# A change to a kernel

A Trainium2 kernel in Tile for eight cores. Each change is traced through the code before it is run; then its result is given, and at the end why.

## The inputs

From the reference program:

~~~python
kernel_name = 'mk_early_fusion_d1_tok_img768_r4_15b259'
~~~

The reference program's inputs, by name, type and shape, before any split over the cores:

~~~text
x: bfloat16 [32, 224, 224, 3]
txt: bfloat16 [32, 77, 192]
L0_tok_W: bfloat16 [192, 768]
L0_tok_b: bfloat16 [192]
L0_tok_cls_token: bfloat16 [1, 1, 192]
L0_tok_pos_embed: bfloat16 [1, 197, 192]
L0_attn_Wq: bfloat16 [192, 192]
L0_attn_bq: bfloat16 [192]
L0_attn_Wk: bfloat16 [192, 192]
L0_attn_bk: bfloat16 [192]
L0_attn_Wv: bfloat16 [192, 192]
L0_attn_bv: bfloat16 [192]
L0_attn_Wo: bfloat16 [192, 192]
L0_attn_bo: bfloat16 [192]
L0_ffn_Wsc: bfloat16 [192, 4]
L0_ffn_bsc: bfloat16 [4]
L0_ffn_W1c: bfloat16 [4, 192, 768]
L0_ffn_b1c: bfloat16 [4, 768]
L0_ffn_W2c: bfloat16 [4, 768, 192]
L0_ffn_b2c: bfloat16 [4, 192]
L0_ffn_Wsu: bfloat16 [192, 4]
L0_ffn_bsu: bfloat16 [4]
L0_ffn_W1u: bfloat16 [4, 192, 768]
L0_ffn_b1u: bfloat16 [4, 768]
L0_ffn_W2u: bfloat16 [4, 768, 192]
L0_ffn_b2u: bfloat16 [4, 192]
~~~

## The kernel

This version passes the check below. Parts that the changes do not touch are left out, as marked.

~~~python
import numpy as np
import ml_dtypes
import concourse.bass as bass
from concourse import mybir
F32 = mybir.dt.float32
BF = mybir.dt.bfloat16
U16 = mybir.dt.uint16
I32 = mybir.dt.int32
ALU = mybir.AluOpType
ACTF = mybir.ActivationFunctionType
AX = mybir.AxisListType
NB = 4
S = 274
NT = NB * S
TT = 9
TW = TT * 128
D = 192
F = 768
CAP = 2192
NS = 1536
def input_shard_spec():
    return {
        "x": (("core_a", "core_b", "hbm"), None, None, None),
        "txt": (("core_a", "core_b", "hbm"), None, None),
    }
def _tables():
    bf = ml_dtypes.bfloat16
    r = np.arange(128)
    h4, half, j = r // 32, (r % 32) // 16, r % 16
    cs = np.zeros((128, 3, S), np.float32)
    s = np.arange(S, dtype=np.float32)
    for g in range(3):
        d = 64 * g + 16 * h4 + j
        inv = (1.0 / (np.float32(10000.0) ** ((d // 2).astype(np.float32) * 2.0 / D))).astype(np.float32)
# ... lines 35 to 40 stand in the diff
        ind[1, S * b] = 1.0
        ind[0, S * b + 1 : S * b + 197] = 1.0
    valid = np.zeros((128, TT), np.float32)
    valid[:] = ((np.arange(TT)[None, :] * 128 + r[:, None]) < NT).astype(np.float32)
    tb = np.zeros((128, 264), np.float32)
    tb[:, 0:128] = r[:, None] < r[None, :]
    tb[:, 128:256] = r[:, None] % 16 == r[None, :] % 16
    tb[:, 256:264] = r[:, None] // 16 == np.arange(8)[None, :]
    tf = np.zeros((128, 192), np.float32)
    tf[:, 0:96] = 16 * np.arange(96)
    tf[:, 96:112] = np.arange(16) - 7.5
    tf[:, 112:121] = 128 * np.arange(9) - 2
    tf[:, 121:133] = np.arange(12)
    tf[:, 133] = r
    tf[:, 134] = r - 64
    tf[:, 136:154] = np.repeat(128 * (np.arange(9) - 9), 2)
    tf[:, 154:163] = (1 - valid) * 1536 - 7.5
# ... lines 58 to 65 stand in the diff
    )
def kernel(tc, ins, outs):
# ... lines 68 to 76 stand in the diff
    tf_d = nc.inline_tensor(tf_np, name="tf_tab")
    with tc.sbuf_pool(name="const", bufs=1) as cp, tc.sbuf_pool(name="work", bufs=3) as wp, tc.psum_pool(
# ... lines 79 to 187 stand in the diff
                    )
                pv = ps[:].rearrange("p w (b h e) -> p e b h w", b=NB, e=2)
                for e in range(2):
                    dst = (
                        XT[:, 2 * th + e, 0:NT]
# ... lines 193 to 227 stand in the diff
                    z[:], lhsT=XT[:, s, 128 * t : 128 * t + 128], rhs=ws[:, s, :], start=(s == 0), stop=False
# ... lines 229 to 390 stand in the diff
        nc.vector.tensor_tensor(
            out=df[:], in0=lg[:, :, 0, :], in1=mx[:, :, 0:1].broadcast_to([128, TT, 4]), op=ALU.subtract
        )
        nc.scalar.activation(out=df[:], in_=df[:], func=ACTF.Exp)
        mxb = mx[:].unsqueeze(3).broadcast_to([128, TT, 2, 4])
        eq = cp.tile([128, TT, 2, 4], F32, name="eq")
        nc.vector.tensor_tensor(out=eq[:], in0=lg[:], in1=mxb, op=ALU.is_equal)
        oh = cp.tile([128, TT, 2, 4], BF, name="oh")
        cm = cp.tile([128, TT, 2], F32, name="cm")
        nc.vector.tensor_copy(out=oh[:, :, :, 0], in_=eq[:, :, :, 0])
        nc.vector.tensor_tensor(out=oh[:, :, :, 1], in0=eq[:, :, :, 1], in1=eq[:, :, :, 0], op=ALU.is_gt)
        nc.vector.tensor_tensor(out=cm[:], in0=eq[:, :, :, 1], in1=eq[:, :, :, 0], op=ALU.max)
        nc.vector.tensor_tensor(out=oh[:, :, :, 2], in0=eq[:, :, :, 2], in1=cm[:], op=ALU.is_gt)
        nc.vector.tensor_tensor(out=cm[:], in0=cm[:], in1=eq[:, :, :, 2], op=ALU.max)
# ... lines 405 to 407 left out
        nc.vector.tensor_tensor(out=oh8, in0=oh8, in1=valid.unsqueeze(2).broadcast_to([128, TT, 8]), op=ALU.mult)
        pc = cp.tile([128, TT], F32, name="pc")
        nc.vector.tensor_reduce(out=pc[:], in_=df[:], axis=AX.X, op=ALU.add)
# ... lines 411 to 413 left out
        nc.vector.tensor_tensor(
            out=v4[:], in0=ohc, in1=pc[:].unsqueeze(1).broadcast_to([128, 4, TT]), op=ALU.mult
# ... lines 416 to 418 left out
        hs = [cp.tile([128, NS, 2], BF, name=f"hs{l}", tag=("tB", "tC")[l], bufs=1) for l in range(2)]
# ... lines 420 to 422 left out
        with tc.collective(replica_groups=[list(range(8))], shared_outs=[every[:]], sems=1) as cc:
            (recv,) = cc.sems
            cc.remote_dma_broadcast_einops(
                every[:], v4[:].rearrange("p e t -> p (e t)"), remote_sem=recv, repeat="R p f -> S p R f"
            )
            tot = cp.tile([128, 8], BF, name="tot")
            with nc.allow_low_precision(reason="counts up to 9 are exact in bf16"):
                nc.vector.tensor_reduce(out=tot[:], in_=oh72.rearrange("p (t x) -> p x t", x=8), axis=AX.X, op=ALU.add)
            pr = m1([128, 80])
            nc.tensor.matmul(pr[:, 0:72], lhsT=tri, rhs=oh72, start=True, stop=False, skip_group_check=True)
            for j in range(1, TT):
                nc.tensor.matmul(
                    pr[:, 8 * j : 72], lhsT=on128[:], rhs=oh72[:, 0 : 72 - 8 * j], start=False, stop=(j == TT - 1),
                    skip_group_check=True,
                )
            nc.tensor.matmul(pr[:, 72:80], lhsT=on128[:], rhs=tot[:], start=True, stop=True, skip_group_check=True)
            kc = cp.tile([128, 8, 9], BF, name="kc")
            nc.vector.tensor_tensor(
                out=kc[:], in0=pr[:, 72:80].unsqueeze(2).broadcast_to([128, 8, 9]),
                in1=k9.unsqueeze(1).broadcast_to([128, 8, 9]), op=ALU.is_gt,
            )
            nb = cp.tile([128, 2, 4], F32, name="nb")
            nc.vector.tensor_reduce(out=nb[:].rearrange("p l e -> p (l e)"), in_=kc[:], axis=AX.X, op=ALU.add)
            nc.vector.tensor_copy(out=st[:, :, 1:4], in_=nb[:, :, 0:3])
            nc.vector.tensor_tensor(out=st[:, :, 2:4], in0=st[:, :, 2:4], in1=nb[:, :, 0:2], op=ALU.add)
            nc.vector.tensor_tensor(out=st[:, :, 3:4], in0=st[:, :, 3:4], in1=nb[:, :, 0:1], op=ALU.add)
            t1 = cp.tile([128, TT, 8], F32, name="t1")
            nc.vector.scalar_tensor_tensor(
                out=t1[:], in0=st[:].rearrange("p l e -> p (l e)").unsqueeze(1).broadcast_to([128, TT, 8]),
                scalar=128.0, in1=pr[:, 0:72].rearrange("p (t x) -> p t x", x=8), op0=ALU.mult, op1=ALU.add,
            )
            nc.vector.tensor_tensor(out=t1[:], in0=t1[:], in1=oh8, op=ALU.mult)
            sl = cp.tile([128, TT, 2], F32, name="sl")
            nc.vector.tensor_reduce(
                out=sl[:], in_=t1[:].rearrange("p t (l e) -> p t l e", l=2), axis=AX.X, op=ALU.add
            )
            nc.vector.tensor_tensor(
                out=sl[:], in0=sl[:], in1=inval.unsqueeze(2).broadcast_to([128, TT, 2]), op=ALU.add
# ... lines 461 to 463 left out
            nc.vector.tensor_scalar(out=hi[:], in0=sl[:], scalar1=RND, scalar2=RND, op0=ALU.add, op1=ALU.subtract)
            lo = cp.tile([128, TT, 2], F32, name="lo")
            nc.vector.tensor_tensor(out=lo[:], in0=sl[:], in1=hi[:], op=ALU.subtract)
            lo18 = lo[:].rearrange("p t l -> p (t l)")
            A = cp.tile([128, 18, 16], BF, name="A")
            nc.vector.tensor_tensor(
                out=A[:], in0=lo18.unsqueeze(2).broadcast_to([128, 18, 16]),
                in1=lo16.unsqueeze(1).broadcast_to([128, 18, 16]), op=ALU.is_equal,
# ... lines 472 to 474 left out
            nc.vector.tensor_tensor(
                out=AA[:, :, 1, :], in0=A[:], in1=tcon.unsqueeze(2).broadcast_to([128, 18, 16]), op=ALU.mult
# ... lines 477 to 480 left out
            for l in range(2):
                nc.vector.tensor_tensor(
                    out=B[l][:], in0=hi[:, :, l : l + 1].broadcast_to([128, TT, 96]),
                    in1=hi96.unsqueeze(1).broadcast_to([128, TT, 96]), op=ALU.is_equal,
                )
                ps = m1([128, 96])
                for t in range(TT):
                    nc.tensor.matmul(
                        ps[0:32, :], lhsT=AA[:, 2 * t + l].rearrange("p a b -> p (a b)"), rhs=B[l][:, t, :],
# ... lines 490 to 493 left out
                ps = m1([128, 96])
# ... lines 495 to 503 left out
                if l == 0:
                    nc.vector.tensor_tensor(
                        out=cj[:], in0=i12.unsqueeze(1).unsqueeze(3).broadcast_to([128, 2, 12, 3]),
                        in1=st[:, :, 1:4].unsqueeze(2).broadcast_to([128, 2, 12, 3]), op=ALU.is_ge,
                    )
                    nc.vector.tensor_reduce(out=ejf[:], in_=cj[:], axis=AX.X, op=ALU.add)
                    nc.vector.tensor_copy(out=eji[:, 0:12], in_=ejf[:, 0, :])
                    nc.vector.tensor_scalar_add(eji[:, 12:24], ejf[:, 1, :], 4.0)
            for l in range(2):
                nc.gpsimd.tensor_scalar(
                    out=YT[l][64:128, 0:NS, 1].rearrange("p (j s) -> p j s", s=128),
                    in0=ejf[64:128, l, :].unsqueeze(2).broadcast_to([64, 12, 128]),
# ... lines 516 to 518 left out
            m8b = m8.unsqueeze(1).broadcast_to([128, 18, 8])
            nc.vector.tensor_tensor(
                out=RL[:, 0], in0=lo18.unsqueeze(2).broadcast_to([128, 18, 8]), in1=m8b, op=ALU.mult
            )
            nc.vector.tensor_tensor(
                out=RL[:, 1], in0=hi[:].rearrange("p t l -> p (t l)").unsqueeze(2).broadcast_to([128, 18, 8]),
                in1=m8b, op=ALU.mult,
            )
            ps = m1([128, 144])
            for k in range(2):
                nc.tensor.matmul(
                    ps[:], lhsT=msel, rhs=RL[:, k].rearrange("p a b -> p (a b)"), start=(k == 0), stop=(k == 1)
                )
            nc.vector.tensor_scalar(
                out=idt[:].rearrange("p t l s -> p (t l s)"), in0=ps[:], scalar1=2.0, scalar2=15.0,
                op0=ALU.mult, op1=ALU.add,
# ... lines 535 to 543 left out
        def bisect(it):
            w = 2.0 ** (-it - 1)
            cmp_ = wp.tile([128, 4, 72], BF, name="cmp_")
            nc.vector.tensor_tensor(
                out=cmp_[:], in0=ev[:], in1=cand[:].unsqueeze(2).broadcast_to([128, 4, 72]), op=ALU.is_ge
            )
            cnt = wp.tile([128, 4], BF, name="cnt")
            with nc.allow_low_precision(reason="counts up to 72 are exact in bf16"):
                nc.vector.tensor_reduce(out=cnt[:], in_=cmp_[:], axis=AX.X, op=ALU.add)
            ps = m1([128, 4])
            nc.tensor.matmul(ps[:], lhsT=on128[:], rhs=cnt[:], start=True, stop=True)
            stp = wp.tile([128, 4], F32, name="stp")
            nc.vector.tensor_scalar(
                out=stp[:], in0=ps[:], scalar1=float(CAP), scalar2=w, op0=ALU.is_ge, op1=ALU.mult
            )
            nc.vector.scalar_tensor_tensor(
                out=cand[:], in0=stp[:], scalar=(-w / 2 if it + 1 < NIT else -w), in1=cand[:], op0=ALU.add, op1=ALU.add
# ... lines 561 to 565 left out
        G = [cp.tile([128, TW, 2], BF, name=f"G{l}", tag=("tG", "tH")[l], bufs=1) for l in range(2)]
        tmp = cp.tile([128, TT, D], F32, name="tmp", tag="tF", bufs=1)
        ga_ = {}
        def stage1(j):
            l, jj = divmod(j, 12)
            p1 = s2([128, 2, 512])
# ... lines 572 to 575 left out
            for m in range(6):
                o = pf[:, 128 * m : 128 * m + 128]
                nc.tensor.matmul(
                    o, lhsT=w1a[:, bass.ds(v, 1), 128 * m : 128 * m + 128].rearrange("p a b -> p (a b)"), rhs=x0,
                    start=True, stop=False, skip_group_check=True,
                )
                nc.tensor.matmul(
                    o, lhsT=w1b[:, bass.ds(v, 1), 128 * m : 128 * m + 128].rearrange("p a b -> p (a b)"), rhs=x1,
                    start=False, stop=True, skip_group_check=True,
                )
            ga = wp.tile([128, 6, 128], BF, name="ga")
            nc.scalar.activation(out=ga[:].rearrange("p a b -> p (a b)"), in_=pf[:, 0:768], func=ACTF.Gelu)
            ga_[j] = ga
        yb_ = {}
        def stage2(j):
            ga = ga_.pop(j)
            Y = m1([128, D])
            for m in range(6):
                nc.tensor.matmul(
                    Y[:], lhsT=ga[:, m, :], rhs=w2[:, bass.ds(ev_regs[j], 1), m, :].rearrange("p a b -> p (a b)"),
                    start=(m == 0), stop=(m == 5),
                )
            yb = wp.tile([128, D], BF, name="yb")
            nc.scalar.copy(out=yb[:], in_=Y[:])
            yb_[j] = yb
        def stage3(j):
# ... lines 602 to 609 stand in the diff
                for q in range(3):
                    nc.gpsimd.indirect_copy(
                        G[l][:, 384 * q : 384 * q + 384, :], YT[l][:],
                        idq[l][:, 24 * q : 24 * q + 24], i_know_this_is_slow=True,
                    )
        idq = []
        for l in range(2):
            q_ = cp.tile([128, 72], U16, name=f"idq{l}")
            nc.vector.tensor_copy(out=q_[:].rearrange("p (t s) -> p t s", s=8), in_=idt[:, :, l, :])
            idq.append(q_)
        def back(l, t):
            z = m1([128, D])
            nc.tensor.matmul(
                z[:], lhsT=G[l][0:68, 128 * t : 128 * t + 128, 1], rhs=b2[0:68, l, :], start=True, stop=False,
# ... lines 624 to 630 stand in the diff
        for j in range(26):
            if j < 24:
                stage1(j)
            if 1 <= j < 25:
                stage2(j - 1)
            if j >= 2:
                stage3(j - 2)
            if j < NIT:
                bisect(j)
            if 16 <= j < 25:
                z = back(0, j - 16)
                nc.vector.tensor_tensor(out=tmp[:, j - 16, :], in0=z[:], in1=h[:, j - 16, :], op=ALU.add)
        dl = cp.tile([128, 4, TT], F32, name="dl")
        nc.vector.tensor_tensor(
            out=dl[:], in0=v4[:], in1=cand[:].unsqueeze(2).broadcast_to([128, 4, TT]), op=ALU.is_lt
        )
        nc.vector.tensor_tensor(out=dl[:], in0=dl[:], in1=ohc, op=ALU.mult)
        dr = cp.tile([128, TT], F32, name="dr")
        nc.vector.tensor_reduce(out=dr[:], in_=dl[:].rearrange("p e t -> p t e"), axis=AX.X, op=ALU.add)
        mine = cp.tile([128, TT, D], BF, name="mine")
        gath = cp.tile([128, 8, TT, D], BF, name="gath", tag="tA", bufs=1)
        for t in range(TT):
            z = back(1, t)
            nc.vector.scalar_tensor_tensor(
                out=mine[:, t, :], in0=z[:], scalar=dr[:, t : t + 1], in1=tmp[:, t, :], op0=ALU.mult, op1=ALU.add
            )
        ov = out[:, :, :].rearrange("b s d -> (b s) d").rearrange("(r n) d -> n r d", r=8)
        with tc.collective(replica_groups=[list(range(8))], shared_outs=[gath[:]], sems=3) as cc:
            for q in range(3):
                cc.remote_dma_broadcast_einops(
                    gath[:, :, 3 * q : 3 * q + 3, :], mine[:, 3 * q : 3 * q + 3, :], remote_sem=cc.sems[q],
                    repeat="R p t f -> S p R t f",
                )
            for q in range(3):
                cc.wait_inc(cc.sems[q], 16, acquire=[gath[:, :, 3 * q : 3 * q + 3, :]])
                for t in range(3 * q, 3 * q + 3):
                    n = min(128, NT - 128 * t)
                    eng = nc.sync if t % 2 else nc.scalar
                    eng.dma_start(out=ov[128 * t : 128 * t + n, :, :], in_=gath[0:n, :, t, :])
~~~

## The check

Each version is built for the chip and then run in the instruction-level simulator with its race detector on. The run must end, and the outputs must be finite and agree with the reference within bounds. A version can fail by a data race, a semaphore race, a deadlock, NaN or inf, wrong values, a read of memory that it has not written, or a refusal by the build. The simulator fills memory that was never written with NaN and refuses most reads of bytes that still belong to an earlier tile. Tile gives a tile its slot at its first write; tiles of one tag take their slots in the order in which the code first writes them, while other ready work may be reordered; a deadlock over slots is found when the kernel is built.

## Change 1, to the kernel above

~~~diff
--- before.py
+++ after.py
@@ -35,6 +35,7 @@
         ang = s[None, :] * inv[:, None]
         sgn = np.where(d % 2 == 0, -1.0, 1.0)[:, None]
         cs[:, g, :] = np.where(half[:, None] == 0, np.cos(ang), sgn * np.sin(ang))
+    ident = np.eye(128, dtype=np.float32)
     dup = ((r[:, None] // 32 == r[None, :] // 32) & (r[:, None] % 16 == r[None, :] % 16)).astype(np.float32)
     ind = np.zeros((2, TW), np.float32)
     for b in range(NB):
@@ -58,8 +59,7 @@
     tf[:, 163:172] = valid
     return (
         cs.astype(bf),
-        dup.astype(bf),
-        np.eye(128, dtype=np.float32).astype(bf),
+        np.concatenate([ident, dup], 1).astype(bf),
         ind.astype(bf),
         tb.astype(bf),
         tf,
@@ -68,9 +68,8 @@
     nc = tc.nc
     out = outs[0]
     I = {k: v[tuple(slice(None) for _ in v.shape)] for k, v in ins.items()}
-    cs_np, dup_np, id_np, ind_np, tb_np, tf_np = _tables()
+    cs_np, id_np, ind_np, tb_np, tf_np = _tables()
     cs_d = nc.inline_tensor(cs_np, name="cs_tab")
-    dup_d = nc.inline_tensor(dup_np, name="dup_tab")
     id_d = nc.inline_tensor(id_np, name="id_tab")
     ind_d = nc.inline_tensor(ind_np, name="ind_tab")
     tb_d = nc.inline_tensor(tb_np, name="tb_tab")
@@ -79,109 +78,112 @@
         name="ps", bufs=1
     ) as pp:
         def m1(shape, dt=F32):
-            return pp.tile(shape, dt, tag="m1", bufs=4, name="m1")
-        def s2(shape):
-            return pp.tile(shape, F32, tag="s2", bufs=2, name="s2")
+            return pp.tile(shape, dt, tag="m1", bufs=2, name="m1")
+        def s2(shape, dt=F32):
+            return pp.tile(shape, dt, tag="s2", bufs=2, name="s2")
+        def ol(nm):
+            return pp.tile([128, S], F32, tag=nm, bufs=1, name=nm)
         xr = cp.tile([112, 8, 672], BF, name="xr", tag="tB", bufs=1)
         xv = I["x"].rearrange("b (h e i) w c -> (b h e) i (w c)", e=2, i=8)
-        for q in range(2):
-            nc.sync.dma_start(out=xr[:, :, 336 * q : 336 * q + 336], in_=xv[:, :, 336 * q : 336 * q + 336])
-        ident = cp.tile([128, 128], BF, name="ident")
-        nc.scalar.dma_start(out=ident[:], in_=id_d[:, :])
-        wt0 = cp.tile([128, F], BF, name="wt0")
-        wt1 = cp.tile([64, F], BF, name="wt1")
-        nc.scalar.dma_start(out=wt0[:], in_=I["L0_tok_W"][0:128, :])
-        nc.scalar.dma_start(out=wt1[:], in_=I["L0_tok_W"][128:192, :])
+        idd = cp.tile([128, 256], BF, name="idd")
+        ident, dup = idd[:, 0:128], idd[:, 128:256]
+        wt = cp.tile([128, 2, F], BF, name="wt")
+        wqk = cp.tile([128, 2, 2, D], BF, name="wqk")
+        wv = cp.tile([128, 2, D], BF, name="wv")
+        cs = cp.tile([128, 3, S], BF, name="cs")
         hb = nc.dram_tensor("hb_scratch", [NT, D], BF)
         hbv = hb[:, :].rearrange("(b s) d -> b s d", b=NB)
+        add = cp.tile([128, TT, D], BF, name="add", tag="tG", bufs=1)
+        ind = cp.tile([128, TW], BF, name="ind", tag="tH", bufs=1)
+        bc = cp.tile([128, D], BF, name="bc")
+        wos = cp.tile([128, 3, D], BF, name="wos")
+        nc.sync.dma_start(out=xr[:, 0:4, :], in_=xv[:, 0:4, :])
+        nc.sync.dma_start(out=xr[:, 4:8, :], in_=xv[:, 4:8, :])
+        nc.scalar.dma_start(out=idd[:], in_=id_d[:, :])
+        nc.scalar.dma_start(out=wt[:, 0, :], in_=I["L0_tok_W"][0:128, :])
+        nc.scalar.dma_start(out=wt[0:64, 1, :], in_=I["L0_tok_W"][128:192, :])
         nc.gpsimd.dma_start(out=hbv[:, 0:197, :], in_=I["L0_tok_pos_embed"][0:1, :, :].broadcast_to([NB, 197, D]))
         nc.gpsimd.dma_start(out=hbv[:, 197:S, :], in_=I["txt"])
-        ind = cp.tile([128, TW], BF, name="ind", tag="tH", bufs=1)
-        nc.gpsimd.memset(ind[:], 0.0)
+        for qk, nm in enumerate("qk"):
+            w = I["L0_attn_W" + nm]
+            nc.scalar.dma_start(out=wqk[:, 0, qk, :], in_=w[0:128, :])
+            nc.sync.dma_start(out=wqk[0:64, 1, qk, :], in_=w[128:192, :])
+            nc.sync.dma_start(
+                out=wqk[64:65, 1, qk, :], in_=I["L0_attn_b" + nm].rearrange("(o d) -> o d", o=1)
+            )
+        dm = cp.tile([128, 8], F32, name="dm")
+        nc.vector.memset(dm[:], 0.0)
+        nc.scalar.activation(out=dm[:], in_=dm[:], func=ACTF.Exp)
+        nc.vector.memset(ind[:], 0.0)
+        nc.vector.memset(bc[:], 0.0)
+        nc.vector.memset(add[:, 8, :], 0.0)
         nc.sync.dma_start(out=ind[0:2, :], in_=ind_d[:, :])
-        bc = cp.tile([128, D], BF, name="bc")
-        nc.gpsimd.memset(bc[:], 0.0)
         nc.sync.dma_start(out=bc[0:1, :], in_=I["L0_tok_b"].rearrange("(o d) -> o d", o=1))
         nc.sync.dma_start(out=bc[1:2, :], in_=I["L0_tok_cls_token"][0, :, :])
-        add = cp.tile([128, TT, D], BF, name="add", tag="tG", bufs=1)
-        nc.gpsimd.memset(add[:, 8, :], 0.0)
         nc.sync.dma_start(out=add[:, 0:8, :], in_=hb[0:1024, :].rearrange("(t p) d -> p t d", p=128))
         nc.sync.dma_start(out=add[0:72, 8, :], in_=hb[1024:1096, :])
-        cs = cp.tile([128, 3, S], BF, name="cs")
-        nc.scalar.dma_start(out=cs[:], in_=cs_d[:, :, :])
-        dup = cp.tile([128, 128], BF, name="dup")
-        nc.scalar.dma_start(out=dup[:], in_=dup_d[:, :])
-        def load_w(nm, bname):
-            a = cp.tile([128, D], BF, name=nm + "_a")
-            b = cp.tile([65, D], BF, name=nm + "_b")
-            w = I["L0_attn_" + nm]
-            nc.scalar.dma_start(out=a[:], in_=w[0:128, :])
-            nc.scalar.dma_start(out=b[0:64, :], in_=w[128:192, :])
-            nc.scalar.dma_start(out=b[64:65, :], in_=I["L0_attn_" + bname].rearrange("(o d) -> o d", o=1))
-            return a, b
-        def strips(nm, src):
-            res = []
-            for k, t in enumerate(src):
-                P = t.shape[0]
-                o = cp.tile([P, 3, 4, 2, 16], BF, name=f"{nm}_s{k}")
-                for g in range(3):
-                    sv = t[:, 64 * g : 64 * g + 64].rearrange("p (h j) -> p h j", h=4)
-                    nc.gpsimd.tensor_copy(out=o[:, g, :, 0, :], in_=sv)
-                    sp = t[:, 64 * g : 64 * g + 64].rearrange("p (h i two) -> p h i two", h=4, two=2)
-                    op = o[:, g, :, 1, :].rearrange("p h (i two) -> p h i two", two=2)
-                    nc.gpsimd.tensor_copy(out=op[:, :, :, 0], in_=sp[:, :, :, 1])
-                    nc.gpsimd.tensor_copy(out=op[:, :, :, 1], in_=sp[:, :, :, 0])
-                res.append(o)
-            return res
-        wqs = strips("wq", load_w("Wq", "bq"))
-        wks = strips("wk", load_w("Wk", "bk"))
-        wv = load_w("Wv", "bv")
-        wos = cp.tile([128, 3, D], BF, name="wos")
-        nc.gpsimd.memset(wos[:], 0.0)
+        nc.scalar.dma_start(out=wv[:, 0, :], in_=I["L0_attn_Wv"][0:128, :])
+        nc.sync.dma_start(out=wv[0:64, 1, :], in_=I["L0_attn_Wv"][128:192, :])
+        nc.sync.dma_start(out=wv[64:65, 1, :], in_=I["L0_attn_bv"].rearrange("(o d) -> o d", o=1))
+        nc.sync.dma_start(out=cs[:], in_=cs_d[:, :, :])
+        XT = cp.tile([128, 6, TW], BF, name="XT", tag="tA", bufs=1)
+        nc.gpsimd.memset(XT[:, :, NT:TW], 0.0)
+        XTb = XT[:, :, 0:NT].rearrange("p s (b f) -> p s b f", b=NB)
+        nc.gpsimd.memset(XTb[:, :, :, 197:S], 0.0)
+        nc.gpsimd.memset(XTb[:, :, :, 0:1], 0.0)
+        mhalf = cp.tile([128, 1], F32, name="mhalf")
+        nc.gpsimd.memset(mhalf[:], -0.5)
+        rk = cp.tile([128, 3, NB, 384], BF, name="rk", tag="tE", bufs=1)
+        nc.gpsimd.memset(rk[:, :, :, S:384], 0.0)
+        vt = cp.tile([128, NB, 3, 208], BF, name="vt", tag="tD", bufs=1)
+        nc.vector.memset(vt[:, :, 2, :], 0.0)
+        nc.vector.memset(vt[:, :, :, 192:208], 1.0)
+        on32 = cp.tile([128, 32], BF, name="on32")
+        nc.vector.memset(on32[:], 1.0)
+        aT = cp.tile([128, 3, TW], BF, name="aT")
+        nc.vector.memset(aT[:, :, NT:TW], 0.0)
+        nc.vector.memset(wos[:], 0.0)
         for h4 in range(4):
-            nc.scalar.dma_start(
+            nc.sync.dma_start(
                 out=wos[32 * h4 : 32 * h4 + 16, :, :],
                 in_=I["L0_attn_Wo"].rearrange("(g h j) d -> h j g d", g=3, h=4)[h4],
             )
-        nc.scalar.dma_start(out=wos[16:17, 0, :], in_=I["L0_attn_bo"].rearrange("(o d) -> o d", o=1))
-        XT = cp.tile([128, 6, TW], BF, name="XT", tag="tA", bufs=1)
-        nc.gpsimd.memset(XT[:, :, NT:TW], 0.0)
-        for s in range(6):
-            XTb = XT[:, s, 0:NT].rearrange("p (b f) -> p b f", b=NB)
-            nc.gpsimd.memset(XTb[:, :, 0:1], 0.0)
-            nc.gpsimd.memset(XTb[:, :, 197:S], 0.0)
-        wtp = []
-        for nm, t in (("0", wt0), ("1", wt1)):
-            P = t.shape[0]
-            o = cp.tile([P, 16, 48], BF, name="wtp" + nm)
+        nc.sync.dma_start(out=wos[112:113, 2, :], in_=I["L0_attn_bo"].rearrange("(o d) -> o d", o=1))
+        NR = 3
+        nrs = []
+        for i in range(NR):
+            n_ = cp.tile([128, 256], BF, name=f"nr{i}")
+            nc.vector.memset(n_[:, 192:256], 0.0)
+            nc.vector.memset(n_[:, 192:193], 1.0)
+            nrs.append(n_)
+        wtp = cp.tile([128, 2, 16, 48], BF, name="wtp")
+        wtq = cp.tile([128, 2, 3, 16, 16], BF, name="wtq")
+        for k, P in ((0, 128), (1, 64)):
             for c in range(3):
-                nc.gpsimd.tensor_copy(
-                    out=o[:].rearrange("p i (j c) -> p i j c", c=3)[:, :, :, c],
-                    in_=t[:, 256 * c : 256 * c + 256].rearrange("p (i j) -> p i j", i=16),
-                )
-            o2 = cp.tile([P, 3, 16, 16], BF, name="wtq" + nm)
-            nc.gpsimd.tensor_copy(out=o2[:], in_=o[:].rearrange("p i (t u) -> p t i u", t=3))
-            wtp.append(o2)
+                nc.vector.tensor_copy(
+                    out=wtp[0:P, k].rearrange("p i (j c) -> p i j c", c=3)[:, :, :, c],
+                    in_=wt[0:P, k, 256 * c : 256 * c + 256].rearrange("p (i j) -> p i j", i=16),
+                )
+            nc.scalar.copy(out=wtq[0:P, k], in_=wtp[0:P, k].rearrange("p i (t u) -> p t i u", t=3))
         ws = cp.tile([128, 6, D], BF, name="ws")
         for th in range(3):
             ps = m1([128, 2, D], BF)
             for e in range(2):
-                nc.tensor.transpose(
-                    ps[:, e, 0:128], wtp[0][:, th, 8 * e : 8 * e + 8, :].rearrange("p i u -> p (i u)"), ident[:]
-                )
-                nc.tensor.transpose(
-                    ps[:, e, 128:192], wtp[1][:, th, 8 * e : 8 * e + 8, :].rearrange("p i u -> p (i u)"), ident[0:64, 0:64]
-                )
-            nc.vector.tensor_copy(out=ws[:, 2 * th : 2 * th + 2, :], in_=ps[:])
+                for k, P in ((0, 128), (1, 64)):
+                    nc.tensor.transpose(
+                        ps[:, e, 128 * k : 128 * k + P],
+                        wtq[0:P, k, th, 8 * e : 8 * e + 8, :].rearrange("p i u -> p (i u)"),
+                        ident[0:P, 0:P],
+                    )
+            nc.scalar.copy(out=ws[:, 2 * th : 2 * th + 2, :], in_=ps[:])
         xq = cp.tile([112, 14, 3, 8, 16], BF, name="xq", tag="tC", bufs=1)
-        k = 0
-        for hf in range(2):
-            for th in range(3):
-                (nc.vector if th < 2 else nc.gpsimd).tensor_copy(
-                    out=xq[:, 7 * hf : 7 * hf + 7, th],
-                    in_=xr[:].rearrange("p i (w t u) -> p t w i u", t=3, u=16)[:, th, 7 * hf : 7 * hf + 7],
-                )
-                ps = m1([128, 7, 112], BF)
+        xrv = xr[:].rearrange("p i (w t u) -> p t w i u", t=3, u=16)
+        for th in range(3):
+            nc.vector.tensor_copy(out=xq[:, 0:7, th], in_=xrv[:, th, 0:7])
+            nc.gpsimd.tensor_copy(out=xq[:, 7:14, th], in_=xrv[:, th, 7:14])
+        for th in range(3):
+            for hf in range(2):
+                ps = s2([128, 7, 112], BF)
                 for w in range(7):
                     nc.tensor.transpose(
                         ps[:, w, :], xq[:, 7 * hf + w, th].rearrange("p i u -> p (i u)"), ident[0:112, 0:112]
@@ -193,35 +195,45 @@
                         .rearrange("p (b f) -> p b f", b=NB)[:, :, 1:197]
                         .rearrange("p b (h w) -> p b h w", w=14)[:, :, :, 7 * hf : 7 * hf + 7]
                     )
-                    if k % 2:
+                    if e:
                         nc.scalar.copy(out=dst, in_=pv[:, e])
                     else:
                         nc.vector.tensor_copy(out=dst, in_=pv[:, e])
-                    k += 1
+        sqk = cp.tile([128, 2, 2, 12, 2, 16], BF, name="sqk")
+        for kk, P in ((0, 128), (1, 65)):
+            sv = wqk[0:P, kk].rearrange("p q (h j) -> p q h j", j=16)
+            nc.vector.tensor_copy(out=sqk[0:P, kk, :, :, 0, :], in_=sv)
+            for qk in range(2):
+                sp_ = wqk[0:P, kk, qk].rearrange("p (h i two) -> p h i two", h=12, two=2)
+                op_ = sqk[0:P, kk, qk, :, 1, :].rearrange("p h (i two) -> p h i two", two=2)
+                nc.vector.tensor_copy(out=op_[:, :, :, 0], in_=sp_[:, :, :, 1])
+                nc.vector.tensor_copy(out=op_[:, :, :, 1], in_=sp_[:, :, :, 0])
         h = cp.tile([128, TT, D], F32, name="h")
-        mhalf = cp.tile([128, 1], F32, name="mhalf")
-        nc.gpsimd.memset(mhalf[:], -0.5)
-        def layernorm(t, dst0, dst1):
-            st = wp.tile([128, 6], F32, name="st")
-            nc.vector.bn_stats(out=st[:], in_=h[:, t, :])
-            mv = wp.tile([128, 2], F32, name="mv")
-            nc.vector.bn_aggr(out=mv[:], in_=st[:])
-            rs = wp.tile([128, 1], F32, name="rs")
+        hnT = cp.tile([128, 2, TW], BF, name="hnT")
+        qf = cp.tile([128, 3, NT], BF, name="qf", tag="tF", bufs=1)
+        lnc = [0]
+        def stats(t):
+            st_ = wp.tile([128, 6], F32, name="st")
+            nc.vector.bn_stats(out=st_[:], in_=h[:, t, :])
+            mv = wp.tile([128, 2], F32, name="mv", bufs=4)
+            nc.vector.bn_aggr(out=mv[:], in_=st_[:])
+            rs = wp.tile([128, 1], F32, name="rs", bufs=4)
             nc.gpsimd.tensor_scalar_add(rs[:], mv[:, 1:2], 1e-5)
             nc.gpsimd.tensor_tensor(out=rs[:], in0=rs[:], in1=mhalf[:], op=ALU.pow)
-            nr = wp.tile([128, D], BF, name="nr")
+            return mv, rs
+        def norm(t, mvrs, dst):
+            mv, rs = mvrs
+            nr = nrs[lnc[0] % NR]
+            lnc[0] += 1
             nc.vector.tensor_scalar(
-                out=nr[:], in0=h[:, t, :], scalar1=mv[:, 0:1], scalar2=rs[:], op0=ALU.subtract, op1=ALU.mult
+                out=nr[:, 0:D], in0=h[:, t, :], scalar1=mv[:, 0:1], scalar2=rs[:], op0=ALU.subtract, op1=ALU.mult
             )
             ps = m1([128, 2, 128], BF)
-            nc.tensor.transpose(ps[:, 0, :], nr[:, 0:128], ident[:])
-            nc.tensor.transpose(ps[0:64, 1, :], nr[:, 128:192], ident[:])
-            nc.scalar.copy(out=dst0[:, 128 * t : 128 * t + 128], in_=ps[:, 0, :])
-            nc.vector.tensor_copy(out=dst1[0:64, 128 * t : 128 * t + 128], in_=ps[0:64, 1, :])
-        hnT0 = cp.tile([128, TW], BF, name="hnT0")
-        hnT1 = cp.tile([65, TW], BF, name="hnT1")
-        nc.gpsimd.memset(hnT1[64:65, :], 1.0)
-        for t in range(TT):
+            nc.tensor.transpose(ps[:, 0, :], nr[:, 0:128], ident)
+            nc.tensor.transpose(ps[:, 1, :], nr[:, 128:256], ident)
+            nc.scalar.copy(out=dst, in_=ps[:])
+        held = {}
+        def frontA(t):
             z = m1([128, D])
             for s in range(6):
                 nc.tensor.matmul(
@@ -229,162 +241,209 @@
                 )
             nc.tensor.matmul(z[:], lhsT=ind[:, 128 * t : 128 * t + 128], rhs=bc[:], start=False, stop=True)
             nc.vector.tensor_tensor(out=h[:, t, :], in0=z[:], in1=add[:, t, :], op=ALU.add)
-            layernorm(t, hnT0, hnT1)
-        qf = cp.tile([128, 3, NT], BF, name="qf", tag="tF", bufs=1)
-        rk = cp.tile([128, 3, NB, 384], BF, name="rk", tag="tE", bufs=1)
-        nc.gpsimd.memset(rk[:, :, :, S:384], 0.0)
-        vt = cp.tile([128, NB, 3, 12, 32], BF, name="vt", tag="tD", bufs=1)
-        nc.gpsimd.memset(vt[:], 0.0)
-        nc.gpsimd.memset(vt[:, :, :, :, 16:17], 1.0)
-        on32 = cp.tile([128, 32], BF, name="on32")
-        nc.gpsimd.memset(on32[:], 1.0)
-        aT = cp.tile([128, 3, TW], BF, name="aT")
-        nc.gpsimd.memset(aT[:, :, NT:TW], 0.0)
-        for b in range(NB):
+            held[t] = stats(t)
+        def frontB(t):
+            norm(t, held.pop(t), hnT[:, :, 128 * t : 128 * t + 128])
+        def proj(b, g, qk):
+            ps = m1([128, S])
+            for kk, P in ((0, 128), (1, 65)):
+                nc.tensor.matmul(
+                    ps[:],
+                    lhsT=sqk[0:P, kk, qk, 4 * g : 4 * g + 4].rearrange("p h f j -> p (h f j)"),
+                    rhs=hnT[0:P, kk, S * b : S * b + S],
+                    start=(kk == 0),
+                    stop=(kk == 1),
+                )
+            return ps
+        def qproj(b, g):
+            ps = proj(b, g, 0)
+            nc.vector.tensor_tensor(out=qf[:, g, S * b : S * b + S], in0=ps[:], in1=cs[:, g, :], op=ALU.mult)
+        def kproj(b, g):
+            ps = proj(b, g, 1)
+            kf = wp.tile([128, S], BF, name="kf")
+            nc.vector.tensor_tensor(out=kf[:], in0=ps[:], in1=cs[:, g, :], op=ALU.mult)
+            held["k", b, g] = kf
+        def kdup(b, g):
+            ps2 = m1([128, S])
+            nc.tensor.matmul(ps2[:], lhsT=dup, rhs=held.pop(("k", b, g))[:], start=True, stop=True)
+            nc.scalar.copy(out=rk[:, g, b, 0:S], in_=ps2[:])
+        def vproj(b, kt):
+            m = min(128, S - 128 * kt)
+            ps = m1([128, D])
+            for kk, P in ((0, 128), (1, 65)):
+                nc.tensor.matmul(
+                    ps[0:m, :],
+                    lhsT=hnT[0:P, kk, S * b + 128 * kt : S * b + 128 * kt + m],
+                    rhs=wv[0:P, kk, :],
+                    start=(kk == 0),
+                    stop=(kk == 1),
+                )
+            nc.vector.tensor_copy(out=vt[0:m, b, kt, 0:192], in_=ps[0:m, :])
+        OFF = (0, 274, 420)
+        pts = {}
+        OL = {}
+        def score(b, g, hp):
             c0 = S * b
-            for g in range(3):
-                for wsx, isq in ((wqs, True), (wks, False)):
-                    ps = m1([128, S])
-                    for kk, hn in enumerate((hnT0, hnT1)):
+            sp = s2([128, 2, 512])
+            for kt in range(3):
+                for hh in range(2):
+                    r0 = 32 * (2 * hp + hh)
+                    n = S - 128 * kt
+                    nc.tensor.matmul(
+                        sp[:, hh, OFF[kt] : OFF[kt] + n],
+                        lhsT=rk[r0 : r0 + 32, g, b, 128 * kt : 128 * kt + 128],
+                        rhs=qf[r0 : r0 + 32, g, c0 + 128 * kt : c0 + S],
+                        start=True,
+                        stop=True,
+                        skip_group_check=True,
+                    )
+            pt = wp.tile([128, 2, 548], BF, name="pt", bufs=4)
+            nc.scalar.activation(out=pt[:, :, 0:438], in_=sp[:, :, 0:438], func=ACTF.Exp, scale=0.25)
+            pm = pt[:].rearrange("p h (k c) -> p h k c", c=274)[:, :, :, 0:128]
+            nc.gpsimd.affine_select(
+                out=pm, in_=pm, pattern=[[0, 2], [0, 2], [1, 128]], compare_op=ALU.is_ge, fill=0.0, base=0,
+                channel_multiplier=-1,
+            )
+            pm2 = pt[:, :, 420:438]
+            nc.gpsimd.affine_select(
+                out=pm2, in_=pm2, pattern=[[0, 2], [1, 18]], compare_op=ALU.is_ge, fill=0.0, base=0,
+                channel_multiplier=-1,
+            )
+            pts[b, g, hp] = pt
+        def av(b, g, hp):
+            if hp == 0:
+                OL[b, g] = (ol("O"), ol("L"))
+            O, L = OL[b, g]
+            pt = pts.pop((b, g, hp))
+            for dst in (O, L):
+                for kt in range(3):
+                    for hh in range(2):
+                        h4 = 2 * hp + hh
+                        n = S - 128 * kt
+                        c = 16 * (4 * g + h4)
                         nc.tensor.matmul(
-                            ps[:],
-                            lhsT=wsx[kk][:, g].rearrange("p h f j -> p (h f j)"),
-                            rhs=hn[:, c0 : c0 + S],
-                            start=(kk == 0),
-                            stop=(kk == 1),
+                            dst[32 * h4 : 32 * h4 + 32, 128 * kt : S],
+                            lhsT=vt[:, b, kt, c : c + 32] if dst is O else on32[:],
+                            rhs=pt[:, hh, OFF[kt] : OFF[kt] + n],
+                            start=(kt == 0),
+                            stop=(kt == 2),
+                            skip_group_check=True,
                         )
-                    if isq:
-                        nc.vector.tensor_tensor(out=qf[:, g, c0 : c0 + S], in0=ps[:], in1=cs[:, g, :], op=ALU.mult)
-                    else:
-                        kf = wp.tile([128, S], BF, name="kf")
-                        nc.vector.tensor_tensor(out=kf[:], in0=ps[:], in1=cs[:, g, :], op=ALU.mult)
-                        ps2 = m1([128, S])
-                        nc.tensor.matmul(ps2[:], lhsT=dup[:], rhs=kf[:], start=True, stop=True)
-                        nc.scalar.copy(out=rk[:, g, b, 0:S], in_=ps2[:])
-            for kt in range(3):
-                m = min(128, S - 128 * kt)
-                ps = m1([128, D])
-                for kk, hn in enumerate((hnT0, hnT1)):
-                    nc.tensor.matmul(
-                        ps[0:m, :],
-                        lhsT=hn[:, c0 + 128 * kt : c0 + 128 * kt + m],
-                        rhs=wv[kk][:],
-                        start=(kk == 0),
-                        stop=(kk == 1),
-                    )
-                nc.vector.tensor_copy(
-                    out=vt[0:m, b, kt, :, 0:16], in_=ps[0:m, :].rearrange("p (h j) -> p h j", h=12)
-                )
-            for g in range(3):
-                O = m1([128, S])
-                L = m1([128, S])
-                for hp in range(2):
-                    sp = s2([128, 2, 512])
-                    for kt in range(3):
-                        for hh in range(2):
-                            r0 = 32 * (2 * hp + hh)
-                            o0 = (0, 274, 420)[kt]
-                            n = S - 128 * kt
-                            nc.tensor.matmul(
-                                sp[:, hh, o0 : o0 + n],
-                                lhsT=rk[r0 : r0 + 32, g, b, 128 * kt : 128 * kt + 128],
-                                rhs=qf[r0 : r0 + 32, g, c0 + 128 * kt : c0 + S],
-                                start=True,
-                                stop=True,
-                                skip_group_check=True,
-                            )
-                    pt = wp.tile([128, 2, 548], BF, name="pt")
-                    nc.scalar.activation(out=pt[:, :, 0:438], in_=sp[:, :, 0:438], func=ACTF.Exp, scale=0.25)
-                    pm = pt[:].rearrange("p h (k c) -> p h k c", c=274)[:, :, :, 0:128]
-                    nc.gpsimd.affine_select(
-                        out=pm, in_=pm, pattern=[[0, 2], [0, 2], [1, 128]], compare_op=ALU.is_ge, fill=0.0, base=0,
-                        channel_multiplier=-1,
-                    ) if False else None
-                    for hh in range(2):
-                        pm = pt[:, hh].rearrange("p (k c) -> p k c", c=274)[:, :, 0:128]
-                        nc.gpsimd.affine_select(
-                            out=pm, in_=pm, pattern=[[0, 2], [1, 128]], compare_op=ALU.is_ge, fill=0.0, base=0,
-                            channel_multiplier=-1,
-                        )
-                    pm2 = pt[:, :, 420:438]
-                    nc.gpsimd.affine_select(
-                        out=pm2, in_=pm2, pattern=[[0, 2], [1, 18]], compare_op=ALU.is_ge, fill=0.0, base=0,
-                        channel_multiplier=-1,
-                    )
-                    for dst, lw in ((O, None), (L, on32)):
-                        for kt in range(3):
-                            for hh in range(2):
-                                h4 = 2 * hp + hh
-                                o0 = (0, 274, 420)[kt]
-                                n = S - 128 * kt
-                                w_ = vt[:, b, kt, 4 * g + h4, :] if lw is None else lw[:]
-                                nc.tensor.matmul(
-                                    dst[32 * h4 : 32 * h4 + 32, 128 * kt : S],
-                                    lhsT=w_,
-                                    rhs=pt[:, hh, o0 : o0 + n],
-                                    start=(kt == 0),
-                                    stop=(kt == 2),
-                                    skip_group_check=True,
-                                )
+            if hp == 1:
+                del OL[b, g]
                 rl = wp.tile([128, S], F32, name="rl")
                 nc.vector.reciprocal(out=rl[:], in_=L[:])
-                nc.vector.tensor_tensor(out=aT[:, g, c0 : c0 + S], in0=O[:], in1=rl[:], op=ALU.mult)
+                nc.vector.tensor_tensor(out=aT[:, g, S * b : S * b + S], in0=O[:], in1=rl[:], op=ALU.mult)
         w1a = cp.tile([128, 8, F], BF, name="w1a")
         w1b = cp.tile([65, 8, F], BF, name="w1b")
         w2 = cp.tile([128, 8, 6, D], BF, name="w2")
         b2 = cp.tile([128, 2, D], BF, name="b2")
-        nc.vector.memset(b2[0:64], 0.0)
-        nc.vector.tensor_copy(out=b2[0:64, :, 128:192], in_=ident[0:64, 0:64].unsqueeze(1).broadcast_to([64, 2, 64]))
         wr0 = cp.tile([128, 8], BF, name="wr0")
         wr1 = cp.tile([65, 8], BF, name="wr1")
-        for ci, c in enumerate(("c", "u")):
-            e0 = 4 * ci
-            W1 = I["L0_ffn_W1" + c]
-            nc.sync.dma_start(out=w1a[:, e0 : e0 + 4, :], in_=W1[:, 0:128, :].rearrange("e k f -> k e f"))
-            nc.sync.dma_start(out=w1b[0:64, e0 : e0 + 4, :], in_=W1[:, 128:192, :].rearrange("e k f -> k e f"))
-            nc.sync.dma_start(
-                out=w1b[64:65, e0 : e0 + 4, :], in_=I["L0_ffn_b1" + c].rearrange("(o e) f -> o e f", o=1)
-            )
-            for e in range(4):
-                nc.sync.dma_start(
-                    out=w2[:, e0 + e, :, :], in_=I["L0_ffn_W2" + c][e].rearrange("(m p) d -> p m d", p=128)
-                )
-            nc.sync.dma_start(out=b2[64:68, ci, :], in_=I["L0_ffn_b2" + c])
-            nm = "L0_ffn_Ws" + c
-            nc.sync.dma_start(out=wr0[:, e0 : e0 + 4], in_=I[nm][0:128, :])
-            nc.sync.dma_start(out=wr1[0:64, e0 : e0 + 4], in_=I[nm][128:192, :])
-            nc.sync.dma_start(out=wr1[64:65, e0 : e0 + 4], in_=I["L0_ffn_bs" + c].rearrange("(o e) -> o e", o=1))
         tf = cp.tile([128, 192], F32, name="tf")
-        nc.sync.dma_start(out=tf[:], in_=tf_d[:, :])
         tb = cp.tile([128, 264], BF, name="tb")
-        nc.sync.dma_start(out=tb[:], in_=tb_d[:, :])
+        on128 = cp.tile([128, 128], BF, name="on128")
+        gT = cp.tile([128, TW + 8, 2], BF, name="gT")
+        st = cp.tile([128, 2, 4], F32, name="stt")
+        lg = cp.tile([128, TT, 2, 4], F32, name="lg")
         tri, msel, m8 = tb[:, 0:128], tb[:, 128:256], tb[:, 256:264]
         hi96, lo16, k9, i12 = tf[:, 0:96], tf[:, 96:112], tf[:, 112:121], tf[:, 121:133]
         pcol, pm64, tcon, inval, valid = tf[:, 133:134], tf[:, 134:135], tf[:, 136:154], tf[:, 154:163], tf[:, 163:172]
-        on128 = cp.tile([128, 128], BF, name="on128")
-        nc.vector.memset(on128[:], 1.0)
-        gT = cp.tile([128, TW + 8, 2], BF, name="gT")
-        nc.vector.memset(gT[64:128, :, 1], 1.0)
-        nc.vector.memset(gT[:, TW : TW + 2, 0], 0.0)
-        nc.vector.memset(gT[0:64, TW : TW + 2, 1], 0.0)
-        YT = [cp.tile([128, NS + 16, 2], BF, name=f"YT{l}", tag=("tD", "tE")[l], bufs=1) for l in range(2)]
-        for l in range(2):
-            nc.vector.memset(YT[l][:, NS : NS + 16, :], 0.0)
-        st = cp.tile([128, 2, 4], F32, name="stt")
-        nc.vector.memset(st[:], 0.0)
-        lg = cp.tile([128, TT, 2, 4], F32, name="lg")
-        for t in range(TT):
+        def load_ffn():
+            nc.sync.dma_start(out=tf[:], in_=tf_d[:, :])
+            nc.sync.dma_start(out=tb[:], in_=tb_d[:, :])
+            for ci, c in enumerate("cu"):
+                e0 = 4 * ci
+                nm = "L0_ffn_Ws" + c
+                nc.sync.dma_start(out=wr0[:, e0 : e0 + 4], in_=I[nm][0:128, :])
+                nc.sync.dma_start(out=wr1[0:64, e0 : e0 + 4], in_=I[nm][128:192, :])
+                nc.sync.dma_start(out=wr1[64:65, e0 : e0 + 4], in_=I["L0_ffn_bs" + c].rearrange("(o e) -> o e", o=1))
+                W1 = I["L0_ffn_W1" + c]
+                nc.sync.dma_start(out=w1a[:, e0 : e0 + 4, :], in_=W1[:, 0:128, :].rearrange("e k f -> k e f"))
+                nc.sync.dma_start(out=w1b[0:64, e0 : e0 + 4, :], in_=W1[:, 128:192, :].rearrange("e k f -> k e f"))
+                nc.sync.dma_start(
+                    out=w1b[64:65, e0 : e0 + 4, :], in_=I["L0_ffn_b1" + c].rearrange("(o e) f -> o e f", o=1)
+                )
+                for e in range(4):
+                    nc.sync.dma_start(
+                        out=w2[:, e0 + e, :, :], in_=I["L0_ffn_W2" + c][e].rearrange("(m p) d -> p m d", p=128)
+                    )
+                nc.sync.dma_start(out=b2[64:68, ci, :], in_=I["L0_ffn_b2" + c])
+        def ffn_consts():
+            nc.gpsimd.memset(b2[0:64], 0.0)
+            nc.gpsimd.tensor_copy(
+                out=b2[0:64, :, 128:192], in_=ident[0:64, 0:64].unsqueeze(1).broadcast_to([64, 2, 64])
+            )
+            nc.gpsimd.memset(on128[:], 1.0)
+            nc.gpsimd.memset(gT[64:128, TW : TW + 2, 1], 1.0)
+            nc.gpsimd.memset(gT[:, TW : TW + 2, 0], 0.0)
+            nc.gpsimd.memset(gT[0:64, TW : TW + 2, 1], 0.0)
+            nc.gpsimd.memset(st[:], 0.0)
+        def woA(t):
             z = m1([128, D])
             for g in range(3):
                 nc.tensor.matmul(
                     z[:], lhsT=aT[:, g, 128 * t : 128 * t + 128], rhs=wos[:, g, :], start=(g == 0), stop=(g == 2)
                 )
             nc.vector.tensor_tensor(out=h[:, t, :], in0=z[:], in1=h[:, t, :], op=ALU.add)
-            layernorm(t, gT[:, 0:TW, 0], gT[:, 0:TW, 1])
+            held["w", t] = stats(t)
+        def woB(t):
+            norm(t, held.pop(("w", t)), gT[:, 128 * t : 128 * t + 128, :].rearrange("p n k -> p k n"))
+        def woC(t):
             ps = m1([128, 8])
             nc.tensor.matmul(ps[:], lhsT=gT[:, 128 * t : 128 * t + 128, 0], rhs=wr0[:], start=True, stop=False)
             nc.tensor.matmul(ps[:], lhsT=gT[0:65, 128 * t : 128 * t + 128, 1], rhs=wr1[:], start=False, stop=True)
             nc.vector.tensor_copy(out=lg[:, t].rearrange("p c e -> p (c e)"), in_=ps[:])
+        P = lambda f, *a: (lambda: f(*a))
+        def qkv(b):
+            return (
+                [P(kproj, b, 0), P(qproj, b, 0), P(kdup, b, 0), P(kproj, b, 1), P(qproj, b, 1), P(kdup, b, 1)]
+                + [P(kproj, b, 2), P(qproj, b, 2), P(kdup, b, 2)]
+                + [P(vproj, b, kt) for kt in range(3)]
+            )
+        frontA(0)
+        frontA(1)
+        frontB(0)
+        frontA(2)
+        frontB(1)
+        frontB(2)
+        for f in qkv(0):
+            f()
+        load_ffn()
+        ffn_consts()
+        fills = [
+            [P(frontA, 3), P(frontA, 4), P(frontB, 3), P(frontB, 4)] + qkv(1),
+            [P(frontA, 5), P(frontA, 6), P(frontB, 5), P(frontB, 6)] + qkv(2)
+            + [P(woA, 0), P(woA, 1), P(woB, 0), P(woB, 1), P(woC, 0), P(woC, 1)],
+            [P(frontA, 7), P(frontA, 8), P(frontB, 7), P(frontB, 8)] + qkv(3)
+            + [P(woA, 2), P(woA, 3), P(woB, 2), P(woB, 3), P(woC, 2), P(woC, 3)],
+            [lambda: None] * 4 + [P(woA, 4), P(woA, 5), P(woB, 4), P(woB, 5), P(woC, 4), P(woC, 5)],
+        ]
+        units = [(b, g, hp) for b in range(NB) for g in range(3) for hp in range(2)]
+        LAG = 2
+        for k in range(len(units) + LAG):
+            if k < len(units):
+                score(*units[k])
+                fl = fills[units[k][0]]
+                i = k % 6
+                n = len(fl)
+                lo_, hi_ = n * i // 6, n * (i + 1) // 6
+                for f in fl[lo_:hi_]:
+                    f()
+            if k >= LAG:
+                av(*units[k - LAG])
+        woA(6)
+        woA(7)
+        woB(6)
+        woA(8)
+        woB(7)
+        woC(6)
+        woB(8)
+        woC(7)
+        woC(8)
+        YT = [cp.tile([128, NS + 16, 2], BF, name=f"YT{l}", tag=("tD", "tE")[l], bufs=1) for l in range(2)]
+        for l in range(2):
+            nc.gpsimd.memset(YT[l][:, NS : NS + 16, :], 0.0)
         mx = cp.tile([128, TT, 2], F32, name="mx")
         nc.vector.tensor_reduce(out=mx[:], in_=lg[:], axis=AX.X, op=ALU.max)
         df = cp.tile([128, TT, 4], F32, name="df")
@@ -602,8 +661,8 @@
             l, jj = divmod(j, 12)
             yb = yb_.pop(j)
             pt_ = m1([128, 2, 128], BF)
-            nc.tensor.transpose(pt_[:, 0, :], yb[:, 0:128], ident[:])
-            nc.tensor.transpose(pt_[0:64, 1, :], yb[:, 128:192], ident[:])
+            nc.tensor.transpose(pt_[:, 0, :], yb[:, 0:128], ident)
+            nc.tensor.transpose(pt_[0:64, 1, :], yb[:, 128:192], ident)
             nc.vector.tensor_copy(out=YT[l][:, 128 * jj : 128 * jj + 128, 0], in_=pt_[:, 0, :])
             nc.vector.tensor_copy(out=YT[l][0:64, 128 * jj : 128 * jj + 128, 1], in_=pt_[0:64, 1, :])
             if jj == 11:
@@ -624,7 +683,7 @@
                 skip_group_check=True,
             )
             nc.tensor.matmul(
-                z[:, 0:128], lhsT=G[l][:, 128 * t : 128 * t + 128, 0], rhs=ident[:], start=False, stop=True,
+                z[:, 0:128], lhsT=G[l][:, 128 * t : 128 * t + 128, 0], rhs=ident, start=False, stop=True,
                 skip_group_check=True,
             )
             return z
~~~

### Trace

1. The hunks, in order.
 - `_tables`: `ident` and `dup` become one [128, 256] table, and five tables are returned.
 - PSUM pool: tag m1 goes from 4 to 2 bufs, `s2` gains a dtype, and tags O and L appear with one buf each.
 - Loads: merged tiles `idd`, `wt`, `wqk`, `wv`; memsets move between engines; `vt` becomes [128, 4, 3, 208]; the Wo bias row moves to `wos[112:113, 2, :]`.
 - `nrs`: three persistent [128, 256] tiles. `wtp`/`wtq` are merged, and the image transposes use tag s2.
 - Layernorm is split into `stats` and `norm`; `hnT` is [128, 2, TW].
 - Attention becomes `score`/`av` with LAG 2 and `fills`; `pt` gets 4 bufs and one affine_select covers both heads.
 - FFN loads, `woA/B/C`, later `YT` memsets, and `ident` used without `[:]`.

2. Tables. The concatenation order is `[ident, dup]`, and the slices are `idd[:, 0:128], idd[:, 128:256]`, so the names match. The unpack `cs_np, id_np, ind_np, tb_np, tf_np` takes five items from a five-item return. `ident` is now an access pattern, and `ident[0:P, 0:P]` still slices it.

3. PSUM space. m1 takes 2 banks, s2 takes 2 slots of 4096 bytes = 4 banks, and O and L take 1 each: 8 of the 8 banks in the Trainium skill's PSUM page. The bf16 `s2([128, 7, 112], BF)` needs 1568 bytes, which lies inside one bank. It fits exactly.

4. Can two m1 slots deadlock? Each m1 tile is consumed into SBUF before a third is needed: `kproj` drains into `kf`, `qproj` into `qf`, `kdup` into `rk`. Later `pr` stays live only until `t1`, and the next m1 tile uses the other slot. `back`'s `z` is drained by the following add. No tile waits on a third.

5. SBUF slots. `pt`: `score(k)` writes and `av(k-2)` releases, so three are live of four. `mv`/`rs`: at most two are held between A and B calls in the fills, and in the prologue and tail too, against 4. `kf` is popped by the next `kdup`. O and L are written from hp 0, read at hp 1, and next written by the following group. Space: `nrs` against old `nr` +384 bytes, `pt` +2208, and small tiles under 100; slot tD shrinks from 9216 to 6208 (YT). Net growth is negative.

6. Are the `vt` columns all written? Kt 0 and 1 have m = 128 and fill 0:192; `memset(vt[:, :, 2, :], 0.0)` covers kt 2 before `vproj` writes 18 rows; `memset(vt[:, :, :, 192:208], 1.0)` covers the end. The last head has c = 16·11 = 176, and its slice 176:208 stays within 208.

7. Do the extra 16 output rows corrupt the result? For head 0 the rows 16–31 hold head 1's values with head 0's weights. They meet zero rows of `wos`, because `memset(wos[:], 0.0)` precedes loads of rows 32·h4 to 32·h4+15. For head 11 (g = 2, h4 = 3) rows 112–127 sum the ones, so O equals L there and `aT` row 112 is 1. The bias is at exactly `wos[112:113, 2, :]`. The values are finite everywhere, since all weights and values are.

8. Scores. Kt 0 fills 0:274, kt 1 fills 274:420, kt 2 fills 420:438, and Exp reads 0:438. The view `(k c)` with c = 274 picks 0:128 and 274:402, the diagonal blocks of kt 0 and kt 1; 420:438 is the third. The merged pattern `[[0, 2], [0, 2], [1, 128]]` matches the view [128, 2, 2, 128]. Is a pattern of three free dims legal? The SBUF page gives operands a 4-D layout, and the strides are 548, 274 and 1, so the first two even collapse. GpSimd touches only SBUF. Padded keys score 0, become 1 after Exp, and are cleared in kt 2 because p ≥ 18 exceeds every column.

9. Accumulation bits. In `av` the loop order is dst, kt, hh. With kt = 0 `start=True` clears one bank over one quadrant, per the skill's zero-region rule; O and L are separate banks and each head owns its quadrant, so no start clears another head's sum. Kt 0 covers 0:274 and later kt add on 128: and 256:. In `score` the two heads are different row tiles, and each writes its own bank `sp[:, hh]`; a reused slot waits for Exp. The collision of row tiles in one bank does not arise.

10. Ones row. Each `nrs` tile gets zeros at 192:256 and then 1.0 at column 192, and `norm` writes only 0:D. `transpose(ps[:, 1, :], nr[:, 128:256], ident)` gives row 64 = 1 and rows 65–127 = 0, so the copy reads a fully written [128, 2, 128]. `hnT[0:65, 1]` and `gT[0:65, ..., 1]` thus carry the bias row. Row 64 of `wqk` and `wv` is loaded from the biases. Old `gT` rows 65–127 were 1; printed readers use `gT[0:65]`, and the line that forms `x1` is left out, where `w1b` has 65 rows.

11. Producer order of fills. Block b = 0 (k 0–5) runs frontB 3 and 4 and then qkv(1), which needs tokens 274–547, i.e. tiles 2–4. qkv(2) needs 548–821, tiles 4–6. qkv(3) needs 822–1095, tiles 6–8. For woA(0): list 22 long, index 16, slice 14:18 at i = 4, k = 10; `av` of unit 5 ran at k = 7. woA(2) runs at k = 16, and unit 11 at k = 13. woA(4): list of 10, index 4 falls in 3:5 at k = 20, and unit 17 ran at k = 19. The tail woA(6) follows every `av`. All read after their writers.

12. Weight preparation. `wtp[0:P, k]` is written for c = 0, 1, 2, all 48 columns, then copied to `wtq`. Transposes write 0:128 and 128:192 of each e, all even bf16 runs. `sqk` halves 0 and 1 are both filled for rows 0:128 and 0:65, and the lhsT run is 4·2·16 = 128. The rebinding of `P` to a lambda comes after the kernel-level loops; `proj` and `vproj` bind their own.

13. Reused tags. `YT` in tD/tE is first written after the loop, behind all `av` and `score`. `add` and `ind` (tG, tH) end with frontA(8). GpSimd `b2` memset and copy stay within the same partitions, hence the same cores.

14. Weighing: no step reached a failure. The riskiest new access is the 32-column window of `vt` that runs into the next head, closed by the zeroed `wos` rows and the ones at 192:208. The remaining doubt is a builder check of the merged affine_select or a scheduling cycle. The forecast is that the version passes.

Verdict before the run: it passes the check (chance of passing: 84 in 100).

### Result

The version passed the check.

## Why change 1 passed

A near version read memory that it had not written, or went out of bounds:

~~~text
concourse.bass_interp.WorkerFailure: Worker process crashed during simulation: 1 (exit code 1), 2 (exit code 1), 3 (exit code 1), 4 (exit code 1), 5 (exit code 1), 6 (exit code 1), 7 (exit code 1), 8 (exit code 1)
Worker 1 raised RuntimeError: Attempt to read data for sbuf tensor aT_154 (id: 22) accessed memory that's partially uninitialized
(The other workers' errors are in this exception's `raised`, and on stderr.)
~~~

From that version to this one:

~~~diff
--- before.py
+++ after.py
@@ -418,5 +418,5 @@
             [P(frontA, 7), P(frontA, 8), P(frontB, 7), P(frontB, 8)] + qkv(3)
             + [P(woA, 2), P(woA, 3), P(woB, 2), P(woB, 3), P(woC, 2), P(woC, 3)],
-            [P(woA, 4), P(woA, 5), P(woB, 4), P(woB, 5), P(woC, 4), P(woC, 5)],
+            [lambda: None] * 4 + [P(woA, 4), P(woA, 5), P(woB, 4), P(woB, 5), P(woC, 4), P(woC, 5)],
         ]
         units = [(b, g, hp) for b in range(NB) for g in range(3) for hp in range(2)]
~~~

The version holds because every `woA(t)` stands in the program after the `av` that writes its columns of `aT`. Only `aT[:, :, NT:TW]` is memset; the rest comes from the multiply under `if hp == 1`.

`woA(4)` reads columns 512:640. Columns 548:640 belong to b = 2, and their g = 2 strip is written by `av` of unit 17, called at k = 19 (LAG 2). At each k the fills run before `av`. In this version the last list has 10 entries: `woA(4)`, index 4, falls in slice 3:5 at k = 20, and `woA(5)`, index 5, in slice 5:6 at k = 21. Both follow unit 17.

The near version lacks `[lambda: None] * 4`. With 6 entries, one per k, `woA(4)` runs at k = 18 and `woA(5)` at k = 19, still ahead of `av` of unit 17 there. The g = 2 operand is then partly unwritten for `woA(4)` and wholly for `woA(5)`. The message names `aT_154` as "partially uninitialized"; that the read is `woA(4)`'s matmul is likely, since the message names no instruction.

The deciding rule comes from the code, with the language's dependency tracking: a read traced before its writer gets no wait on it.

On a chip. No chip run of this version is shown, and a pass in the simulator leaves that open.

The trace in hindsight. The forecast was right. Step 11 decided it: "index 4 falls in 3:5 at k = 20, and unit 17 ran at k = 19" recounts correctly and is the margin the near version lacks. Step 14 named the `vt` window as the riskiest access instead; the near run puts the narrow place in step 11, where `woA(4)` has a margin of one trip. Step 10 rested in part on the left-out line that forms `x1`, and step 4 could not see any m1 users in the left-out lines. The pass settles both for the simulator, along with the doubts in step 14 about the merged affine_select and a scheduling cycle.

To carry over. When work is spread over a pipelined loop by list position, compute the trip at which each consumer is issued and compare it with the trip of the lagged producer, including which comes first within a trip; list length alone can move a read ahead of its writer.
